# A change to a kernel

A Trainium2 kernel in raw Bass. Each change is traced through the code before it is run; then its result is given, and at the end why.

## The inputs

The reference program's inputs, by name, type and shape:

~~~text
x: float32 [2, 1024, 256]
cond_1024: float32 [2, 256]
L0_cond_Wx: float32 [256, 1024]
L0_cond_Wh: float32 [256, 1024]
L0_cond_b: float32 [1024]
L1_cond_W_router: float32 [8, 512]
L1_cond_router_bias: float32 [8]
L1_cond_s_w1: float32 [2, 512, 256]
L1_cond_s_w3: float32 [2, 512, 256]
L1_cond_s_w2: float32 [2, 256, 512]
L1_cond_r_w1: float32 [8, 256, 256]
L1_cond_r_w2: float32 [8, 256, 256]
~~~

## The kernel

This version passes the check below.

~~~python
from contextlib import ExitStack
import numpy as np
import concourse.bass as bass
from concourse import mybir
ALU = mybir.AluOpType
ACT = mybir.ActivationFunctionType
F32 = mybir.dt.float32
F16 = mybir.dt.float16
U32 = mybir.dt.uint32
AX = mybir.AxisListType
RMAX = bass.bass_isa.ReduceOp.max
P = 128
B, T, D = 2, 1024, 256
KC = D // P
H4 = 4 * D
MC = H4 // P
HC = KC * B
GATES = MC * B
GI, FG, OG = 4 * B, 2 * B, 2 * B
PARTS = 3
NTOK = B * T
BANK = 512
TS = 64
TT = TS * B
NT = T // TS
HS = 8
PIECES = TS // HS
NE = 8
FSH = 1024
NQ = FSH // P
HR = 256
RC = HR // P
S0 = 2.0 ** 20
F_OF, GI_OF, O_OF, C_OF = 1, 2, 3, 4
LOGITS = 1
LT = 3
UP1 = {3 * q + 2: q for q in range(NQ)}
UP3 = {3 * q + 3: q for q in range(NQ)}
DOWN_SH = {3 * q + 4: q for q in range(NQ)}
SPREAD = {26: 0, 29: 1, 42: 2, 47: 3}
ROUTED = (27, 30, 34, 38, 43, 48, 52, 56)
UP_R0 = {s: e for e, s in enumerate(ROUTED)}
UP_R1 = {s + 1: e for e, s in enumerate(ROUTED)}
GATE0 = {s + 2: e for e, s in enumerate(ROUTED)}
GATE1 = {s + 3: e for e, s in enumerate(ROUTED)}
DOWN_R0 = {s + 2: e for e, s in enumerate(ROUTED[1:] + (ROUTED[-1] + 2,))}
DOWN_R1 = {s + 1: e for s, e in DOWN_R0.items()}
LAST = max(DOWN_R1)
TERMS = ((0, 0), (0, 1), (1, 0))
PIECES_XW = [(m, c, j) for m in range(MC) for c in range(KC) for j in range(len(TERMS))]
XW = {0: PIECES_XW[:6], 1: PIECES_XW[6:10]}
XW.update({2 + i: [p] for i, p in enumerate(PIECES_XW[10:])})
XW_END = {s: p[-1][0] for s, p in XW.items() if p[-1][1:] == (KC - 1, len(TERMS) - 1)}
STAGE_AT = 6
def cond_resid_kernel(nc, xT, condT, wx, wh, bT, wr, rb, sw1, sw3, sw2, rw1, rw2, eye, iota, outT):
    with ExitStack() as ctx:
        def sb(name, shape, dt=F32):
            return ctx.enter_context(nc.sbuf_tensor(name, shape, dt))
        def sem(name):
            return ctx.enter_context(nc.semaphore(name))
        def bank(name, n=1):
            return ctx.enter_context(nc.psum_tensor(name, [P, n * BANK], F32))
        gates = bank("gates", 3)
        state, up_sh, up_rt, acc_lg, xw_next = (bank(n) for n in ("state", "up_sh", "up_rt", "acc_lg", "xw_next"))
        gi_ps = gates[:, BANK - PARTS * GI:BANK]
        f_ps = gates[:, BANK:BANK + PARTS * FG]
        o_ps = gates[:, 2 * BANK:2 * BANK + PARTS * OG]
        gif_xw = gates[:, BANK - PARTS * GI:BANK + PARTS * FG].rearrange("p (m j b) -> p m j b", j=PARTS, b=B)[:, :, 2, :]
        o_xw = o_ps.rearrange("p (m j b) -> p m j b", j=PARTS, b=B)[:, :, 2, :]
        gi_sum = gates[:, 0:GI]
        f_sum = gates[:, 2 * BANK - FG:2 * BANK]
        o_sum = gates[:, 3 * BANK - OG:3 * BANK]
        cs = state[:, 0:HC * 3].rearrange("p (c j) -> p c j", j=3)
        a1, a3 = up_sh[:, 0:TT], up_rt[:, 0:TT]
        acc = acc_lg[:, 0:KC * TT]
        logits = acc_lg[:, KC * TT:KC * TT + NE]
        gb_ps = [up_sh[:, j * TT:(j + 1) * TT] for j in range(4)]
        x_sb = sb("x_sb", [P, KC, NTOK + 2 * TT])
        xw = sb("xw", [P, (T + TS) * GATES])
        cond_sb = sb("cond_sb", [P, HC])
        wx_sb = sb("wx_sb", [P, KC, H4])
        wh_sb = sb("wh_sb", [P, KC, H4])
        wh_hi = sb("wh_hi", [P, KC, H4], F16)
        wh_lo = sb("wh_lo", [P, KC, H4], F16)
        wx_part = [sb("wx_hi", [P, KC, H4], F16), sb("wx_lo", [P, KC, H4], F16)]
        x_scaled = sb("x_scaled", [P, KC, TT])
        x_part = [sb("x_hi", [P, KC, TT], F16), sb("x_lo", [P, KC, TT], F16)]
        b_sb = sb("b_sb", [P, MC])
        b_scaled = sb("b_scaled", [P, MC])
        wr_sb = sb("wr_sb", [P, 2 * KC, NE])
        rb_sb = sb("rb_sb", [P, NE])
        sw1_sb = sb("sw1_sb", [P, KC, FSH])
        sw3_sb = sb("sw3_sb", [P, KC, FSH])
        sw2_sb = sb("sw2_sb", [P, NQ, D])
        rw1_sb = sb("rw1_sb", [P, KC, NE * HR])
        rw2_sb = sb("rw2_sb", [P, NE * RC, D])
        eye_sb = sb("eye_sb", [P, P])
        iota_sb = sb("iota_sb", [P, NE])
        wmax = sb("wmax", [P, 3])
        wtop = sb("wtop", [P, 3])
        sc = sb("sc", [P, 8])
        half_p, inv_p = sc[:, 0:1], sc[:, 1:2]
        scale = sb("scale", [P, 5, 3])
        tops, s_wh, s_wx, s_xin = scale[:, 0, :], scale[:, 4, 0:1], scale[:, 4, 1:2], scale[:, 4, 2:3]
        wh_g, xw_scale = sb("wh_g", [P, 1]), sb("xw_scale", [P, 2])
        half_p4 = sb("half_p4", [P, OG])
        hw0 = sb("hw0", [P, GATES])
        hh = sb("hh", [P, KC, 2, B], F16)
        h32 = sb("h32", [P, 2, HS, HC])
        seeds = sb("seeds", [P, 2, HS, GATES])
        fac_add = sb("fac_add", [P, 2, HC, 3])
        fac, addend = fac_add[:, 0, :, :], fac_add[:, 1, :, :]
        gi_out = fac_add[:].rearrange("p a c j -> p (a c j)")[:, 2:2 + 2 * (HC * 3 - 1)].rearrange(
            "p (a z) -> p a z", a=2)[:, :, 0:HC * 3 - 2:3]
        tf = sb("tf", [P, FG])
        tc = sb("tc", [P, HC])
        c_now = sb("c_now", [P, HC])
        to = sb("to", [P, OG])
        to1 = sb("to1", [P, OG])
        cexp = sb("cexp", [P, KC, TT])
        h_part = sb("h_part", [P, 2, KC, HS * B])
        x_new = sb("x_new", [P, KC, TT])
        xt = sb("xt", [P, KC, TT])
        rt = sb("rt", [P, 10, NE])
        m8 = sb("m8", [P, 8])
        i8 = sb("i8", [P, 8], U32)
        if8 = sb("if8", [P, 8])
        den = sb("den", [P, 6])
        gfull = sb("gfull", [P, NE])
        th = sb("th", [P, TT])
        uu = sb("uu", [P, TT])
        hid_sh = sb("hid_sh", [P, TT])
        ge = sb("ge", [P, RC, TT])
        hid_rt = sb("hid_rt", [P, 2, RC, TT])
        osb = sb("osb", [P, KC, TT])
        s_lw, s_xw0, s_x = sem("wh_loaded"), sem("wx_loaded"), sem("x_loaded")
        s_in, s_mw = sem("router_loaded"), sem("moe_weights_loaded")
        s_scale, s_hi, s_lo = sem("scales_ready"), sem("weights_hi_ready"), sem("weights_lo_ready")
        s_parts, s_xpart = sem("next_x_scaled"), sem("next_x_in_parts")
        s_link, s_own = sem("vector_setup_step"), sem("vector_step_done")
        s_setup = sem("vector_setup_done")
        s_top = sem("max_over_partitions")
        s_xwp0, s_xwc0 = sem("first_xw_product"), sem("first_xw_copied")
        s_hhi, s_hlo = sem("h_hi_ready"), sem("h_lo_ready")
        s_mul, s_sum, s_tanh = sem("f_gi_o_multiplied"), sem("f_gi_o_c_summed"), sem("f_gi_o_c_tanh")
        s_piece, s_staged, s_added = sem("piece_of_steps_done"), sem("piece_staged"), sem("h_added_to_x")
        s_xt = sem("tile_copied")
        s_xwp, s_xwe = sem("xw_product"), sem("xw_copied")
        s_lg, s_lc, s_lt = sem("logits"), sem("logits_clamped"), sem("logits_tanh")
        s_chain = sem("vector_router_step")
        s_gate, s_gb = sem("gates_ready"), sem("gates_spread")
        s_up, s_up3, s_act = sem("up_for_scalar"), sem("up_w3_done"), sem("activated")
        s_u, s_hs, s_hr = sem("silu_product"), sem("shared_hidden_ready"), sem("routed_hidden_ready")
        s_dn = sem("mixture_summed")
        s_fin, s_st, s_free = sem("tile_finished"), sem("tile_stored"), sem("output_buffer_free")
        def take_back(eng, s, n):
            eng.wait_ge(s, n)
            eng.sem_inc(s, -n)
        block = ctx.enter_context(nc.Block())
        @block.sync
        def _(sp):
            for dst, src in ((wh_sb[:], wh), (cond_sb[:], condT)):
                sp.dma_start(dst, src).then_inc(s_lw, 16)
            for dst, src in ((wx_sb[:], wx), (b_sb[:], bT)):
                sp.dma_start(dst, src).then_inc(s_xw0, 16)
            sp.dma_start(x_sb[:, :, 0:NTOK], xT).then_inc(s_x, 16)
            for dst, src in ((wr_sb[:], wr), (rb_sb[:], rb), (iota_sb[:], iota), (eye_sb[:], eye)):
                sp.dma_start(dst, src).then_inc(s_in, 16)
            for dst, src in ((sw1_sb, sw1), (sw3_sb, sw3), (sw2_sb, sw2), (rw1_sb, rw1), (rw2_sb, rw2)):
                sp.dma_start(dst[:], src).then_inc(s_mw, 16)
            with sp.Fori(0, NT + 1) as n:
                sp.sem_inc(s_free, 1)
                take_back(sp, s_fin, KC)
                sp.dma_start(outT[:, :, bass.ds(n * TT, TT)], osb[:]).then_inc(s_st, 16)
                take_back(sp, s_st, 16)
        @block.gpsimd
        def _(pool):
            g = nc.gpsimd
            g.memset(x_sb[:, :, NTOK:NTOK + 2 * TT], 0.0).then_inc(s_added, 1)
            g.memset(xt[:], 0.0).then_inc(s_xt, 1)
            pool.wait_ge(s_setup, 3)
            g.partition_all_reduce(wtop[:], wmax[:], P, RMAX).then_inc(s_top, 1)
            pool.wait_ge(s_xwc0, MC + 1)
            g.tensor_copy(seeds[:, 0, :, :].rearrange("p s g -> p (s g)"), xw[:, GATES:(HS + 1) * GATES]).then_inc(s_staged, 1)
            take_back(pool, s_added, 1)
            def split(at):
                g.tensor_tensor(x_scaled[:], x_sb[:, :, at], s_xin.rearrange("p (k t) -> p k t", k=1).broadcast_to([P, KC, TT]),
                                ALU.mult).then_inc(s_parts, 1)
                pool.wait_ge(s_parts, 1)
                g.tensor_copy(x_part[0][:], x_scaled[:]).then_inc(s_parts, 1)
                take_back(pool, s_parts, 2)
                g.tensor_tensor(x_part[1][:], x_scaled[:], x_part[0][:], ALU.subtract).then_inc(s_xpart, 1)
            split(slice(TT, 2 * TT))
            with pool.Fori(0, NT) as it:
                for q in range(PIECES):
                    pool.wait_ge(s_piece, 2 * q + 1)
                    g.tensor_copy(seeds[:, (q + 1) % 2, :, :].rearrange("p s g -> p (s g)"),
                                  xw[:, bass.ds(it * (TS * GATES) + ((q + 1) * HS + 1) * GATES, HS * GATES)]).then_inc(s_staged, 1)
                    if q == PIECES - 1:
                        split(bass.ds((it + 2) * TT, TT))
                    pool.wait_ge(s_piece, 2 * q + 2)
                    g.tensor_tensor(h_part[:, q % 2].rearrange("p k (s b) -> p k s b", b=B),
                                    h32[:, q % 2, :, :].rearrange("p s (k b) -> p k s b", b=B),
                                    inv_p.rearrange("p (k s b) -> p k s b", k=1, s=1).broadcast_to([P, KC, HS, B]),
                                    ALU.mult).then_inc(s_added, 1)
                    pool.wait_ge(s_added, 2 * q + 1)
                    g.tensor_tensor(x_new[:, :, q * HS * B:(q + 1) * HS * B], h_part[:, q % 2],
                                    x_sb[:, :, bass.ds(it * TT + q * HS * B, HS * B)], ALU.add).then_inc(s_added, 1)
                pool.wait_ge(s_added, 2 * PIECES)
                g.tensor_copy(xt[:], x_new[:]).then_inc(s_xt, 1)
                take_back(pool, s_piece, 2 * PIECES)
                take_back(pool, s_added, 2 * PIECES)
        @block.scalar
        def _(act):
            activation = nc.scalar.activation
            nc.scalar.preload_act_table(ACT.Gelu)
            act.wait_ge(s_scale, 1)
            for dst, src, by in ((wh_hi[:, :, 0:D], wh_sb[:, :, 0:D], wh_g[:]), (wh_hi[:, :, D:H4], wh_sb[:, :, D:H4], s_wh),
                                 (wx_part[0][:], wx_sb[:], s_wx)):
                activation(dst, src, ACT.Identity, scale=by).then_inc(s_hi, 1)
            def mixture(s, xw_at=None):
                if s == LT:
                    act.wait_ge(s_lc, 1)
                    activation(rt[:, 1, :], rt[:, 0, :], ACT.Tanh, scale=-1.0 / 64).then_inc(s_lt, 1)
                if s in UP1:
                    act.wait_ge(s_up, UP1[s] + 1)
                    activation(th[:], a1, ACT.Tanh, scale=0.5).then_inc(s_act, 1)
                if s in XW_END and xw_at is not None:
                    m = XW_END[s]
                    act.wait_ge(s_xwp, m + 1)
                    activation(xw_at[:, :, m * B:(m + 1) * B], xw_next[:, 0:TT].rearrange("p (t b) -> p t b", b=B), ACT.Identity,
                               bias=b_scaled[:, m:m + 1], scale=xw_scale[:, 0:1] if m < KC else xw_scale[:, 1:2]).then_inc(s_xwe, 1)
                if s in UP_R1:
                    act.wait_ge(s_up, NQ + UP_R1[s] + 1)
                    activation(ge[:], up_rt[:, 0:RC * TT].rearrange("p (c t) -> p c t", c=RC), ACT.Gelu).then_inc(s_act, 1)
            with act.Fori(0, NT) as it:
                xw_at = xw[:, bass.ds((it + 1) * (TS * GATES), TS * GATES)].rearrange("p (t g) -> p t g", g=GATES)
                for s in range(TS):
                    act.wait_ge(s_sum, 4 * s + F_OF)
                    activation(tf[:], f_sum, ACT.Tanh, scale=0.5 / S0).then_inc(s_tanh, 1)
                    act.wait_ge(s_sum, 4 * s + GI_OF)
                    activation(gi_out, gi_sum.rearrange("p (g c) -> p g c", g=2), ACT.Tanh, scale=0.5 / S0).then_inc(s_tanh, 1)
                    act.wait_ge(s_sum, 4 * s + O_OF)
                    activation(to[:], o_sum, ACT.Tanh, scale=0.5 / S0).then_inc(s_tanh, 1)
                    act.wait_ge(s_sum, 4 * s + C_OF)
                    activation(tc[:], cs[:, :, 2], ACT.Tanh, scale=0.5).then_inc(s_tanh, 1)
                    mixture(s, xw_at)
                take_back(act, s_sum, 4 * TS)
                take_back(act, s_up, NQ + NE)
                take_back(act, s_xwp, MC)
                take_back(act, s_lc, 1)
            for s in range(LAST + 1):
                mixture(s)
        @block.vector
        def _(dve):
            v = nc.vector
            done = [0]
            def link(ins):
                done[0] += 1
                ins.then_inc(s_link, 1)
                dve.wait_ge(s_link, done[0])
            for j, (src, loaded, n) in enumerate(((wh_sb[:], s_lw, 32), (wx_sb[:], s_xw0, 32), (x_sb[:, :, 0:NTOK], s_x, 16))):
                dve.wait_ge(loaded, n)
                v.tensor_reduce(wmax[:, j:j + 1], src, AX.XY, ALU.max, apply_absolute_value=True).then_inc(s_setup, 1)
            dve.wait_ge(s_top, 1)
            link(v.tensor_scalar(tops, wtop[:], 2.0 ** -40, None, ALU.max))
            link(v.tensor_scalar(scale[:, 0, 2:3], scale[:, 0, 2:3], 1.0, None, ALU.add))
            link(v.tensor_scalar(scale[:, 1, :].bitcast(U32), tops.bitcast(U32), 0x7F800000, None, ALU.bitwise_and))
            link(v.reciprocal(scale[:, 2, :], scale[:, 1, :]))
            link(v.tensor_scalar(scale[:, 3, :], scale[:, 2, :], 2.0 ** 13, None, ALU.mult))
            link(v.tensor_copy(scale[:, 4, :], scale[:, 3, :]))
            link(v.tensor_scalar(s_wh, scale[:, 3, 0:1], S0, S0 / 2.0 ** 15, ALU.min, ALU.max))
            v.tensor_scalar(wh_g[:], s_wh, 2.0, None, ALU.mult).then_inc(s_scale, 1)
            link(v.tensor_scalar(inv_p, s_wh, 1.0 / S0, None, ALU.mult))
            link(v.reciprocal(sc[:, 2:3], inv_p))
            link(v.tensor_scalar(half_p, sc[:, 2:3], 0.5, None, ALU.mult))
            link(v.tensor_copy(half_p4[:], half_p.broadcast_to([P, OG])))
            link(v.tensor_tensor(sc[:, 3:4], s_wx, s_xin, ALU.mult))
            link(v.reciprocal(sc[:, 4:5], sc[:, 3:4]))
            link(v.tensor_scalar(xw_scale[:, 0:1], sc[:, 4:5], 2.0 * S0, None, ALU.mult))
            link(v.tensor_scalar(xw_scale[:, 1:2], sc[:, 4:5], S0, None, ALU.mult))
            for j, (dst, src, by, hi) in enumerate(((wh_lo[:, :, 0:D], wh_sb[:, :, 0:D], wh_g[:], wh_hi[:, :, 0:D]),
                                                    (wh_lo[:, :, D:H4], wh_sb[:, :, D:H4], s_wh, wh_hi[:, :, D:H4]),
                                                    (wx_part[1][:], wx_sb[:], s_wx, wx_part[0][:]))):
                dve.wait_ge(s_hi, j + 1)
                v.scalar_tensor_tensor(dst, src, by, hi, ALU.mult, ALU.subtract).then_inc(s_lo, 1)
            for m in range(MC):
                dve.wait_ge(s_xwp0, m + 1)
                v.tensor_scalar(xw[:, 0:TS * GATES].rearrange("p (t g) -> p t g", g=GATES)[:, :, m * B:(m + 1) * B],
                                (up_sh, up_rt)[m % 2][:, 0:TT].rearrange("p (t b) -> p t b", b=B),
                                b_sb[:, m:m + 1], S0 * (2.0 if m < KC else 1.0), ALU.add, ALU.mult).then_inc(s_xwc0, 1)
            link(v.tensor_scalar(b_scaled[:, 0:KC], b_sb[:, 0:KC], 2.0 * S0, None, ALU.mult))
            link(v.tensor_scalar(b_scaled[:, KC:MC], b_sb[:, KC:MC], S0, None, ALU.mult))
            dve.wait_ge(s_xwp0, MC + 1)
            dve.wait_ge(s_xwc0, MC)
            link(v.tensor_scalar(hw0[:], acc_lg[:, 0:GATES], S0, None, ALU.mult))
            link(v.tensor_scalar(hw0[:, 0:HC], hw0[:, 0:HC], 2.0, None, ALU.mult))
            v.tensor_tensor(xw[:, 0:GATES], xw[:, 0:GATES], hw0[:], ALU.add).then_inc(s_xwc0, 1)
            dve.wait_ge(s_xwc0, MC + 1)
            v.tensor_copy(gif_xw, xw[:, 0:GI + FG].rearrange("p (m b) -> p m b", b=B))
            v.tensor_copy(o_xw, xw[:, GI + FG:GATES].rearrange("p (m b) -> p m b", b=B))
            link(v.memset(fac_add[:], 1.0))
            link(v.memset(fac[:, :, 0], 0.0))
            link(v.memset(c_now[:], 0.0))
            link(v.tensor_copy(cexp[:].rearrange("p k (t b) -> p k t b", b=B),
                               cond_sb[:].rearrange("p (k o b) -> p k o b", k=KC, o=1).broadcast_to([P, KC, TS, B])))
            link(v.memset(x_new[:], 0.0))
            v.memset(hh[:], 0.0).then_inc(s_hhi, 1)
            v.memset(hw0[:], 0.0).then_inc(s_hlo, 1)
            lg, nl, e, num, dn, sg, mask, t0, t1, t2 = (rt[:, j, :] for j in range(10))
            total, guarded, inverse, weight, share, half = (den[:, j:j + 1] for j in range(6))
            def mixture(s, ch):
                def chain(ins):
                    ch[0] += 1
                    ins.then_inc(s_chain, 1)
                def chained():
                    dve.wait_ge(s_chain, ch[0])
                if s == LOGITS:
                    dve.wait_ge(s_lg, 1)
                    v.tensor_scalar(lg, logits, 80.0, -80.0, ALU.min, ALU.max).then_inc(s_lc, 1)
                if s == 4:
                    dve.wait_ge(s_lt, 1)
                    chain(v.tensor_scalar(num, nl, 1.0, None, ALU.add))
                    chain(v.tensor_scalar(dn, nl, -1.0, 1.0, ALU.mult, ALU.add))
                    chained()
                    chain(v.reciprocal(t0, dn))
                if s == 5:
                    chained()
                    chain(v.tensor_tensor(e, num, t0, ALU.mult))
                    chained()
                    chain(v.tensor_tensor(t0, e, e, ALU.mult))
                if s in (7, 8):
                    chained()
                    chain(v.tensor_tensor(e, t0, t0, ALU.mult))
                    chained()
                    chain(v.tensor_tensor(t0, e, e, ALU.mult))
                if s == 10:
                    chained()
                    chain(v.tensor_scalar(t1, t0, 1.0, None, ALU.add))
                    chained()
                    chain(v.reciprocal(sg, t1))
                if s == 11:
                    chained()
                    chain(v.tensor_tensor(t0, sg, rb_sb[:], ALU.add))
                    chained()
                    chain(v.max(m8[:], t0))
                if s == 13:
                    chained()
                    chain(v.max_index(i8[:], m8[:], t0))
                    chained()
                    chain(v.tensor_copy(if8[:], i8[:]))
                if s == 14:
                    chained()
                    chain(v.tensor_scalar(t1, iota_sb[:], if8[:, 0:1], None, ALU.is_equal))
                    chained()
                    chain(v.scalar_tensor_tensor(mask, iota_sb[:], if8[:, 1:2], t1, ALU.is_equal, ALU.add))
                if s == 16:
                    chained()
                    chain(v.tensor_tensor(t0, sg, mask, ALU.mult))
                    chained()
                    chain(v.tensor_reduce(total, t0, AX.X, ALU.add))
                if s == 17:
                    chained()
                    chain(v.tensor_scalar(guarded, total, 1e-9, None, ALU.add))
                    chain(v.tensor_scalar(share, total, 1e-9, 0.25, ALU.is_gt, ALU.mult))
                    chain(v.tensor_scalar(half, total, 1e-9, 0.125, ALU.is_le, ALU.mult))
                if s == 19:
                    chained()
                    chain(v.reciprocal(inverse, guarded))
                    chain(v.tensor_scalar(t1, mask, half, None, ALU.mult))
                if s == 20:
                    chained()
                    chain(v.tensor_tensor(weight, inverse, share, ALU.mult))
                    chained()
                    v.scalar_tensor_tensor(gfull[:], t0, weight, t1, ALU.mult, ALU.add).then_inc(s_gate, 1)
                if s in UP3:
                    q = UP3[s]
                    dve.wait_ge(s_act, q + 1)
                    v.scalar_tensor_tensor(uu[:], th[:], 1.0, a1, ALU.add, ALU.mult).then_inc(s_u, 1)
                    dve.wait_ge(s_up3, q + 1)
                    dve.wait_ge(s_u, q + 1)
                    v.scalar_tensor_tensor(hid_sh[:], uu[:], 1.0 / 16, a3, ALU.mult, ALU.mult).then_inc(s_hs, 1)
                for step, half_of in ((GATE0, 0), (GATE1, 1)):
                    if s in step:
                        ex = step[s]
                        if ex == 0 and half_of == 0:
                            dve.wait_ge(s_gb, 1)
                        dve.wait_ge(s_act, NQ + ex + 1)
                        v.tensor_tensor(hid_rt[:, ex % 2, half_of, :], ge[:, half_of, :], gb_ps[ex % 4], ALU.mult).then_inc(s_hr, 1)
                if s == LAST:
                    dve.wait_ge(s_dn, 1)
                    dve.wait_ge(s_free, 1)
                if s in (LAST, LAST + 1):
                    k = s - LAST
                    v.tensor_tensor(osb[:, k, :], acc[:, k * TT:(k + 1) * TT], xt[:, k, :], ALU.add).then_inc(s_fin, 1)
            def parts(ps):
                return ps.rearrange("p (m j b) -> p m b j", j=PARTS, b=B)
            with dve.Fori(0, NT):
                ch = [0]
                for s in range(TS):
                    piece, at = s // HS, s % HS
                    dve.wait_ge(s_mul, 3 * s + F_OF)
                    v.tensor_reduce(f_sum.rearrange("p (m b) -> p m b", b=B), parts(f_ps), AX.X, ALU.add).then_inc(s_sum, 1)
                    dve.wait_ge(s_mul, 3 * s + GI_OF)
                    v.tensor_reduce(gi_sum.rearrange("p (m b) -> p m b", b=B), parts(gi_ps), AX.X, ALU.add).then_inc(s_sum, 1)
                    dve.wait_ge(s_tanh, 4 * s + F_OF)
                    v.scalar_tensor_tensor(addend[:, :, 2], tf[:], 1.0, c_now[:], ALU.add, ALU.mult).then_inc(s_own, 1)
                    dve.wait_ge(s_mul, 3 * s + O_OF)
                    v.tensor_reduce(o_sum.rearrange("p (m b) -> p m b", b=B), parts(o_ps), AX.X, ALU.add).then_inc(s_sum, 1)
                    dve.wait_ge(s_tanh, 4 * s + GI_OF)
                    dve.wait_ge(s_own, 3 * s + 1)
                    v.tensor_tensor_scan(cs.rearrange("p c j -> p (c j)"), fac.rearrange("p c j -> p (c j)"),
                                         addend.rearrange("p c j -> p (c j)"), 0.0, ALU.mult, ALU.add).then_inc(s_sum, 1)
                    if at == 0:
                        dve.wait_ge(s_staged, piece + 1)
                    v.tensor_copy(gif_xw, seeds[:, piece % 2, at, 0:GI + FG].rearrange("p (m b) -> p m b", b=B))
                    dve.wait_ge(s_tanh, 4 * s + O_OF)
                    v.scalar_tensor_tensor(to1[:], to[:], 1.0, half_p4[:], ALU.add, ALU.mult).then_inc(s_own, 1)
                    v.tensor_copy(o_xw, seeds[:, piece % 2, at, GI + FG:GATES].rearrange("p (m b) -> p m b", b=B))
                    dve.wait_ge(s_tanh, 4 * s + C_OF)
                    dve.wait_ge(s_own, 3 * s + 2)
                    ht = to1[:].rearrange("p (k b) -> p k b", b=B), tc[:].rearrange("p (k b) -> p k b", b=B)
                    v.tensor_tensor(hh[:, :, 0, :], *ht, ALU.mult).then_inc(s_hhi, 1)
                    h_now = h32[:, piece % 2, at, :]
                    v.tensor_tensor(h_now, to1[:], tc[:], ALU.mult).then_inc(s_own, 1)
                    ins = v.tensor_scalar(c_now[:], cs[:, :, 2], 0.5, None, ALU.mult)
                    if at in (STAGE_AT, HS - 1):
                        ins.then_inc(s_piece, 1)
                    dve.wait_ge(s_own, 3 * s + 3)
                    v.tensor_tensor(hh[:, :, 1, :], h_now.rearrange("p (k b) -> p k b", b=B), hh[:, :, 0, :],
                                    ALU.subtract).then_inc(s_hlo, 1)
                    mixture(s, ch)
                take_back(dve, s_mul, 3 * TS)
                take_back(dve, s_tanh, 4 * TS)
                take_back(dve, s_own, 3 * TS)
                take_back(dve, s_staged, PIECES)
                take_back(dve, s_chain, ch[0])
                for sem_, n in ((s_lg, 1), (s_lt, 1), (s_act, NQ + NE), (s_up3, NQ), (s_u, NQ), (s_dn, 1), (s_free, 1), (s_gb, 1)):
                    take_back(dve, sem_, n)
            ch = [0]
            for s in range(LAST + 2):
                mixture(s, ch)
        @block.tensor
        def _(pe):
            mm = nc.tensor.matmul
            def low(ps, m0, n):
                for j in range(n):
                    for c in range(KC):
                        at = (j * PARTS + 1) * B
                        mm(ps[:, at:at + B], wh_lo[:, c, (m0 + j) * P:(m0 + j + 1) * P], hh[:, c, 0, :],
                           start=(j == 0 and c == 0), stop=False, skip_group_check=True)
            def high(ps, m0, n):
                for j in range(n):
                    for c in range(KC):
                        at = j * PARTS * B
                        last = mm(ps[:, at:at + 2 * B], wh_hi[:, c, (m0 + j) * P:(m0 + j + 1) * P], hh[:, c, :, :],
                                  start=False, stop=True, skip_group_check=True)
                return last
            def product(ps, w, at):
                for c in range(KC):
                    last = mm(ps, w[:, c, at:at + P], xt[:, c, :], start=(c == 0), stop=(c == KC - 1))
                return last
            def down(w, hid, first, last):
                for k in range(KC):
                    ins = mm(acc[:, k * TT:(k + 1) * TT], w[:, k * P:(k + 1) * P], hid, start=(first and k == 0), stop=last,
                             skip_group_check=True)
                return ins
            def mixture(s, with_xw):
                if s == LOGITS:
                    take_back(pe, s_xt, 1)
                    pe.wait_ge(s_in, 16 * 4)
                    for c in range(KC):
                        mm(logits, xt[:, c, :], wr_sb[:, c, :], start=(c == 0), stop=False)
                    for c in range(KC):
                        last = mm(logits, cexp[:, c, :], wr_sb[:, KC + c, :], start=False, stop=(c == KC - 1))
                    last.then_inc(s_lg, 1)
                    pe.wait_ge(s_mw, 16 * 5)
                if s in UP1:
                    q = UP1[s]
                    if q >= 1:
                        pe.wait_ge(s_hs, q)
                    product(a1, sw1_sb, q * P).then_inc(s_up, 1)
                if s in UP3:
                    q = UP3[s]
                    product(a3, sw3_sb, q * P).then_inc(s_up3, 1)
                if s in DOWN_SH:
                    q = DOWN_SH[s]
                    pe.wait_ge(s_hs, q + 1)
                    down(sw2_sb[:, q, :], hid_sh[:], q == 0, False)
                if s in SPREAD:
                    first = 2 * SPREAD[s]
                    if first == 0:
                        take_back(pe, s_gate, 1)
                    if first >= 4:
                        pe.wait_ge(s_hr, RC * max(e + 1 for e, at in enumerate(ROUTED) if at < s))
                    for ex in (first, first + 1):
                        last = mm(gb_ps[ex % 4], gfull[:, ex:ex + 1].broadcast_to([P, P]), eye_sb[:], start=True, stop=True)
                    if first == 2:
                        last.then_inc(s_gb, 1)
                if s in UP_R0:
                    ex = UP_R0[s]
                    if ex >= 1:
                        pe.wait_ge(s_hr, RC * ex)
                    product(up_rt[:, 0:TT], rw1_sb, ex * HR)
                if s in UP_R1:
                    ex = UP_R1[s]
                    product(up_rt[:, TT:2 * TT], rw1_sb, ex * HR + P).then_inc(s_up, 1)
                for step, half_of in ((DOWN_R0, 0), (DOWN_R1, 1)):
                    if s in step:
                        ex = step[s]
                        pe.wait_ge(s_hr, RC * ex + half_of + 1)
                        last = down(rw2_sb[:, ex * RC + half_of, :], hid_rt[:, ex % 2, half_of, :], False, s == LAST)
                        if s == LAST:
                            last.then_inc(s_dn, 1)
                if with_xw:
                    if s == 0:
                        take_back(pe, s_xpart, 1)
                    for m, c, j in XW.get(s, []):
                        first, final = (c, j) == (0, 0), (c, j) == (KC - 1, len(TERMS) - 1)
                        if first and m >= 1:
                            pe.wait_ge(s_xwe, m)
                        of_w, of_x = TERMS[j]
                        last = mm(xw_next[:, 0:TT], wx_part[of_w][:, c, m * P:(m + 1) * P], x_part[of_x][:, c, :],
                                  start=first, stop=final)
                        if final:
                            last.then_inc(s_xwp, 1)
            pe.wait_ge(s_xw0, 32)
            pe.wait_ge(s_x, 16)
            for m in range(MC):
                if m >= 2:
                    pe.wait_ge(s_xwc0, m - 1)
                for c in range(KC):
                    last = mm((up_sh, up_rt)[m % 2][:, 0:TT], wx_sb[:, c, m * P:(m + 1) * P], x_sb[:, c, 0:TT],
                              start=(c == 0), stop=(c == KC - 1))
                last.then_inc(s_xwp0, 1)
            pe.wait_ge(s_lw, 32)
            for m in range(MC):
                for c in range(KC):
                    last = mm(acc_lg[:, m * B:(m + 1) * B], wh_sb[:, c, m * P:(m + 1) * P],
                              cond_sb[:, c * B:(c + 1) * B], start=(c == 0), stop=(c == KC - 1))
            last.then_inc(s_xwp0, 1)
            pe.wait_ge(s_lo, 3)
            with pe.Fori(0, NT):
                for s in range(TS):
                    pe.wait_ge(s_hhi, s + 1)
                    low(f_ps, 4, 2)
                    low(gi_ps, 0, 4)
                    pe.wait_ge(s_hlo, s + 1)
                    high(f_ps, 4, 2).then_inc(s_mul, 1)
                    high(gi_ps, 0, 4).then_inc(s_mul, 1)
                    low(o_ps, 6, 2)
                    high(o_ps, 6, 2).then_inc(s_mul, 1)
                    mixture(s, True)
                take_back(pe, s_hhi, TS)
                take_back(pe, s_hlo, TS)
                take_back(pe, s_xwe, MC)
                take_back(pe, s_hs, NQ)
                take_back(pe, s_hr, RC * NE)
            for s in range(LAST + 1):
                mixture(s, False)
def kernel(x, cond_1024, L0_cond_Wx, L0_cond_Wh, L0_cond_b, L1_cond_W_router, L1_cond_router_bias,
           L1_cond_s_w1, L1_cond_s_w3, L1_cond_s_w2, L1_cond_r_w1, L1_cond_r_w2):
    import concourse.bacc as bacc
    from concourse.bass_utils import run_bass_kernel_spmd
    def rows(a):
        a = np.asarray(a)
        return np.ascontiguousarray(a.reshape(a.shape[0] // P, P, -1).transpose(1, 0, 2))
    def gate_order(a):
        a = np.asarray(a)
        return np.concatenate([a[..., 3 * D:], a[..., :3 * D]], axis=-1)
    s_w1, s_w3, s_w2, r_w1, r_w2 = (np.asarray(a) for a in (L1_cond_s_w1, L1_cond_s_w3, L1_cond_s_w2, L1_cond_r_w1, L1_cond_r_w2))
    arrays = {
        "xT": rows(np.asarray(x).transpose(2, 1, 0).reshape(D, NTOK)),
        "condT": rows(np.asarray(cond_1024).T).reshape(P, HC),
        "wx": rows(gate_order(L0_cond_Wx)),
        "wh": rows(gate_order(L0_cond_Wh)),
        "bT": np.ascontiguousarray(gate_order(L0_cond_b).reshape(MC, P).T),
        "wr": rows(np.asarray(L1_cond_W_router).T),
        "rb": np.ascontiguousarray(np.broadcast_to(np.asarray(L1_cond_router_bias), (P, NE))),
        "sw1": rows(s_w1.reshape(FSH, D).T),
        "sw3": rows(s_w3.reshape(FSH, D).T),
        "sw2": rows(s_w2.transpose(0, 2, 1).reshape(FSH, D)),
        "rw1": rows(r_w1.reshape(NE * HR, D).T),
        "rw2": rows(r_w2.transpose(0, 2, 1).reshape(NE * HR, D)),
        "eye": np.eye(P, dtype=np.float32),
        "iota": np.ascontiguousarray(np.broadcast_to(np.arange(NE, dtype=np.float32), (P, NE))),
    }
    nc = bacc.Bacc("TRN2", target_bir_lowering=False, num_devices=1)
    args = [nc.dram_tensor(n, a.shape, mybir.dt.from_np(a.dtype), kind="ExternalInput").ap() for n, a in arrays.items()]
    args.append(nc.dram_tensor("outT", (P, KC, TT + NTOK), F32, kind="ExternalOutput").ap())
    cond_resid_kernel(nc, *args)
    r = run_bass_kernel_spmd(nc, [arrays], core_ids=[0])
    got = r.results[0]["outT"][:, :, TT:]
    return np.ascontiguousarray(got.transpose(1, 0, 2).reshape(D, T, B).transpose(2, 1, 0))
~~~

## The check

Each version is built for the chip and then run in the instruction-level simulator with its race detector on. The run must end, and the outputs must be finite and agree with the reference within bounds. A version can fail by a data race, a semaphore race, a deadlock, NaN or inf, wrong values, a read of memory that it has not written, or a refusal by the build. The simulator fills memory that was never written with NaN and refuses most reads of bytes that still belong to an earlier tile. The race detector takes semaphore waits and drains, with what follows from them, as order. Queue order serves between TensorE's matmuls and transposes, except in the row-tile case below; on another engine it does not order a compute instruction's write after an earlier compute instruction's read, whatever the distance. It also counts as data races, when nothing orders them, two engines on one PSUM bank and 32-partition quadrant, reads included; two matmuls from different row tiles of one tiling mode into one bank and quadrant; and two Pool instructions in which different Q7 cores both read or both write the same 16 partitions, the cores being counted from each operand's start partition. A wait on an engine's compute instruction covers its earlier compute instructions. Most reads of SBUF or PSUM bytes last written under another tensor's name are refused, padding included.

## Change 1, to the kernel above

~~~diff
--- before.py
+++ after.py
@@ -36,21 +36,23 @@
 LT = 3
 UP1 = {3 * q + 2: q for q in range(NQ)}
 UP3 = {3 * q + 3: q for q in range(NQ)}
-DOWN_SH = {3 * q + 4: q for q in range(NQ)}
-SPREAD = {26: 0, 29: 1, 42: 2, 47: 3}
-ROUTED = (27, 30, 34, 38, 43, 48, 52, 56)
+SILU = {3 * q + 3: q for q in range(NQ)}
+TIMES = {3 * q + 4: q for q in range(NQ)}
+DOWN_SH = {3 * q + 7 if q < NQ - 1 else 3 * q + 8: q for q in range(NQ)}
+SPREAD = {26: 0, 34: 1, 43: 2, 48: 3}
+ROUTED = (27, 30, 35, 39, 44, 49, 53, 57)
 UP_R0 = {s: e for e, s in enumerate(ROUTED)}
 UP_R1 = {s + 1: e for e, s in enumerate(ROUTED)}
-GATE0 = {s + 2: e for e, s in enumerate(ROUTED)}
-GATE1 = {s + 3: e for e, s in enumerate(ROUTED)}
+GATE = {s + 2: e for e, s in enumerate(ROUTED)}
 DOWN_R0 = {s + 2: e for e, s in enumerate(ROUTED[1:] + (ROUTED[-1] + 2,))}
 DOWN_R1 = {s + 1: e for s, e in DOWN_R0.items()}
 LAST = max(DOWN_R1)
 TERMS = ((0, 0), (0, 1), (1, 0))
 PIECES_XW = [(m, c, j) for m in range(MC) for c in range(KC) for j in range(len(TERMS))]
-XW = {0: PIECES_XW[:6], 1: PIECES_XW[6:10]}
-XW.update({2 + i: [p] for i, p in enumerate(PIECES_XW[10:])})
+XW = {0: PIECES_XW[:6]}
+XW.update({1 + i: [p] for i, p in enumerate(PIECES_XW[6:])})
 XW_END = {s: p[-1][0] for s, p in XW.items() if p[-1][1:] == (KC - 1, len(TERMS) - 1)}
+SPLIT_AT = 5
 STAGE_AT = 6
 def cond_resid_kernel(nc, xT, condT, wx, wh, bT, wr, rb, sw1, sw3, sw2, rw1, rw2, eye, iota, outT):
     with ExitStack() as ctx:
@@ -117,6 +119,7 @@
         c_now = sb("c_now", [P, HC])
         to = sb("to", [P, OG])
         to1 = sb("to1", [P, OG])
+        tpart = sb("tpart", [P, NE])
         cexp = sb("cexp", [P, KC, TT])
         h_part = sb("h_part", [P, 2, KC, HS * B])
         x_new = sb("x_new", [P, KC, TT])
@@ -129,7 +132,7 @@
         gfull = sb("gfull", [P, NE])
         th = sb("th", [P, TT])
         uu = sb("uu", [P, TT])
-        hid_sh = sb("hid_sh", [P, TT])
+        hid_sh = sb("hid_sh", [P, 2, TT])
         ge = sb("ge", [P, RC, TT])
         hid_rt = sb("hid_rt", [P, 2, RC, TT])
         osb = sb("osb", [P, KC, TT])
@@ -146,11 +149,12 @@
         s_piece, s_staged, s_added = sem("piece_of_steps_done"), sem("piece_staged"), sem("h_added_to_x")
         s_xt = sem("tile_copied")
         s_xwp, s_xwe = sem("xw_product"), sem("xw_copied")
+        s_cond = sem("cond_spread")
         s_lg, s_lc, s_lt = sem("logits"), sem("logits_clamped"), sem("logits_tanh")
         s_chain = sem("vector_router_step")
-        s_gate, s_gb = sem("gates_ready"), sem("gates_spread")
+        s_gate = sem("gates_ready")
         s_up, s_up3, s_act = sem("up_for_scalar"), sem("up_w3_done"), sem("activated")
-        s_u, s_hs, s_hr = sem("silu_product"), sem("shared_hidden_ready"), sem("routed_hidden_ready")
+        s_hs, s_hr = sem("shared_hidden_step"), sem("routed_hidden_ready")
         s_dn = sem("mixture_summed")
         s_fin, s_st, s_free = sem("tile_finished"), sem("tile_stored"), sem("output_buffer_free")
         def take_back(eng, s, n):
@@ -170,7 +174,7 @@
                 sp.dma_start(dst[:], src).then_inc(s_mw, 16)
             with sp.Fori(0, NT + 1) as n:
                 sp.sem_inc(s_free, 1)
-                take_back(sp, s_fin, KC)
+                take_back(sp, s_fin, 1)
                 sp.dma_start(outT[:, :, bass.ds(n * TT, TT)], osb[:]).then_inc(s_st, 16)
                 take_back(sp, s_st, 16)
         @block.gpsimd
@@ -196,7 +200,7 @@
                     pool.wait_ge(s_piece, 2 * q + 1)
                     g.tensor_copy(seeds[:, (q + 1) % 2, :, :].rearrange("p s g -> p (s g)"),
                                   xw[:, bass.ds(it * (TS * GATES) + ((q + 1) * HS + 1) * GATES, HS * GATES)]).then_inc(s_staged, 1)
-                    if q == PIECES - 1:
+                    if q == SPLIT_AT:
                         split(bass.ds((it + 2) * TT, TT))
                     pool.wait_ge(s_piece, 2 * q + 2)
                     g.tensor_tensor(h_part[:, q % 2].rearrange("p k (s b) -> p k s b", b=B),
@@ -302,9 +306,11 @@
             link(v.memset(fac_add[:], 1.0))
             link(v.memset(fac[:, :, 0], 0.0))
             link(v.memset(c_now[:], 0.0))
-            link(v.tensor_copy(cexp[:].rearrange("p k (t b) -> p k t b", b=B),
-                               cond_sb[:].rearrange("p (k o b) -> p k o b", k=KC, o=1).broadcast_to([P, KC, TS, B])))
+            v.tensor_copy(cexp[:].rearrange("p k (t b) -> p k t b", b=B),
+                          cond_sb[:].rearrange("p (k o b) -> p k o b", k=KC, o=1).broadcast_to([P, KC, TS, B])).then_inc(s_cond, 1)
             link(v.memset(x_new[:], 0.0))
+            take_back(dve, s_lg, 1)
+            link(v.tensor_copy(tpart[:], logits))
             v.memset(hh[:], 0.0).then_inc(s_hhi, 1)
             v.memset(hw0[:], 0.0).then_inc(s_hlo, 1)
             lg, nl, e, num, dn, sg, mask, t0, t1, t2 = (rt[:, j, :] for j in range(10))
@@ -316,83 +322,78 @@
                 def chained():
                     dve.wait_ge(s_chain, ch[0])
                 if s == LOGITS:
-                    dve.wait_ge(s_lg, 1)
-                    v.tensor_scalar(lg, logits, 80.0, -80.0, ALU.min, ALU.max).then_inc(s_lc, 1)
+                    take_back(dve, s_lg, 1)
+                    chain(v.tensor_tensor(t0, logits, tpart[:], ALU.add))
+                    chained()
+                    v.tensor_scalar(lg, t0, 80.0, -80.0, ALU.min, ALU.max).then_inc(s_lc, 1)
                 if s == 4:
-                    dve.wait_ge(s_lt, 1)
+                    take_back(dve, s_lt, 1)
                     chain(v.tensor_scalar(num, nl, 1.0, None, ALU.add))
                     chain(v.tensor_scalar(dn, nl, -1.0, 1.0, ALU.mult, ALU.add))
+                elif s in (5, 7, 8, 10, 11, 13, 14, 16, 17, 19, 20):
                     chained()
-                    chain(v.reciprocal(t0, dn))
                 if s == 5:
-                    chained()
                     chain(v.tensor_tensor(e, num, t0, ALU.mult))
-                    chained()
-                    chain(v.tensor_tensor(t0, e, e, ALU.mult))
                 if s in (7, 8):
-                    chained()
                     chain(v.tensor_tensor(e, t0, t0, ALU.mult))
-                    chained()
-                    chain(v.tensor_tensor(t0, e, e, ALU.mult))
                 if s == 10:
-                    chained()
                     chain(v.tensor_scalar(t1, t0, 1.0, None, ALU.add))
-                    chained()
-                    chain(v.reciprocal(sg, t1))
                 if s == 11:
-                    chained()
                     chain(v.tensor_tensor(t0, sg, rb_sb[:], ALU.add))
-                    chained()
-                    chain(v.max(m8[:], t0))
                 if s == 13:
-                    chained()
                     chain(v.max_index(i8[:], m8[:], t0))
-                    chained()
-                    chain(v.tensor_copy(if8[:], i8[:]))
                 if s == 14:
-                    chained()
                     chain(v.tensor_scalar(t1, iota_sb[:], if8[:, 0:1], None, ALU.is_equal))
-                    chained()
-                    chain(v.scalar_tensor_tensor(mask, iota_sb[:], if8[:, 1:2], t1, ALU.is_equal, ALU.add))
                 if s == 16:
-                    chained()
                     chain(v.tensor_tensor(t0, sg, mask, ALU.mult))
-                    chained()
-                    chain(v.tensor_reduce(total, t0, AX.X, ALU.add))
                 if s == 17:
-                    chained()
                     chain(v.tensor_scalar(guarded, total, 1e-9, None, ALU.add))
                     chain(v.tensor_scalar(share, total, 1e-9, 0.25, ALU.is_gt, ALU.mult))
                     chain(v.tensor_scalar(half, total, 1e-9, 0.125, ALU.is_le, ALU.mult))
                 if s == 19:
-                    chained()
                     chain(v.reciprocal(inverse, guarded))
                     chain(v.tensor_scalar(t1, mask, half, None, ALU.mult))
                 if s == 20:
+                    chain(v.tensor_tensor(weight, inverse, share, ALU.mult))
+                if s in SILU:
+                    q = SILU[s]
+                    dve.wait_ge(s_act, q + 1)
+                    v.scalar_tensor_tensor(uu[:], th[:], 1.0, a1, ALU.add, ALU.mult).then_inc(s_hs, 1)
+                if s in TIMES:
+                    q = TIMES[s]
+                    dve.wait_ge(s_up3, q + 1)
+                    v.scalar_tensor_tensor(hid_sh[:, q % 2, :], uu[:], 1.0 / 16, a3, ALU.mult, ALU.mult).then_inc(s_hs, 1)
+                if s in GATE:
+                    ex = GATE[s]
+                    dve.wait_ge(s_act, NQ + ex + 1)
+                    v.tensor_tensor(hid_rt[:, ex % 2, :, :], ge[:], gb_ps[ex % 4].rearrange("p (c t) -> p c t", c=1).broadcast_to(
+                        [P, RC, TT]), ALU.mult).then_inc(s_hr, 1)
+                if s in (4, 5, 7, 8, 10, 11, 13, 14, 16, 20):
                     chained()
-                    chain(v.tensor_tensor(weight, inverse, share, ALU.mult))
-                    chained()
+                if s == 4:
+                    chain(v.reciprocal(t0, dn))
+                if s in (5, 7, 8):
+                    chain(v.tensor_tensor(t0, e, e, ALU.mult))
+                if s == 10:
+                    chain(v.reciprocal(sg, t1))
+                if s == 11:
+                    chain(v.max(m8[:], t0))
+                if s == 13:
+                    chain(v.tensor_copy(if8[:], i8[:]))
+                if s == 14:
+                    chain(v.scalar_tensor_tensor(mask, iota_sb[:], if8[:, 1:2], t1, ALU.is_equal, ALU.add))
+                if s == 16:
+                    chain(v.tensor_reduce(total, t0, AX.X, ALU.add))
+                if s == 20:
                     v.scalar_tensor_tensor(gfull[:], t0, weight, t1, ALU.mult, ALU.add).then_inc(s_gate, 1)
-                if s in UP3:
-                    q = UP3[s]
-                    dve.wait_ge(s_act, q + 1)
-                    v.scalar_tensor_tensor(uu[:], th[:], 1.0, a1, ALU.add, ALU.mult).then_inc(s_u, 1)
-                    dve.wait_ge(s_up3, q + 1)
-                    dve.wait_ge(s_u, q + 1)
-                    v.scalar_tensor_tensor(hid_sh[:], uu[:], 1.0 / 16, a3, ALU.mult, ALU.mult).then_inc(s_hs, 1)
-                for step, half_of in ((GATE0, 0), (GATE1, 1)):
-                    if s in step:
-                        ex = step[s]
-                        if ex == 0 and half_of == 0:
-                            dve.wait_ge(s_gb, 1)
-                        dve.wait_ge(s_act, NQ + ex + 1)
-                        v.tensor_tensor(hid_rt[:, ex % 2, half_of, :], ge[:, half_of, :], gb_ps[ex % 4], ALU.mult).then_inc(s_hr, 1)
+                    take_back(dve, s_chain, ch[0])
+                if s == LAST - 1:
+                    take_back(dve, s_act, NQ + NE)
+                    take_back(dve, s_up3, NQ)
                 if s == LAST:
-                    dve.wait_ge(s_dn, 1)
-                    dve.wait_ge(s_free, 1)
-                if s in (LAST, LAST + 1):
-                    k = s - LAST
-                    v.tensor_tensor(osb[:, k, :], acc[:, k * TT:(k + 1) * TT], xt[:, k, :], ALU.add).then_inc(s_fin, 1)
+                    take_back(dve, s_dn, 1)
+                    take_back(dve, s_free, 1)
+                    v.tensor_tensor(osb[:], acc.rearrange("p (k t) -> p k t", k=KC), xt[:], ALU.add).then_inc(s_fin, 1)
             def parts(ps):
                 return ps.rearrange("p (m j b) -> p m b j", j=PARTS, b=B)
             with dve.Fori(0, NT):
@@ -434,11 +435,8 @@
                 take_back(dve, s_tanh, 4 * TS)
                 take_back(dve, s_own, 3 * TS)
                 take_back(dve, s_staged, PIECES)
-                take_back(dve, s_chain, ch[0])
-                for sem_, n in ((s_lg, 1), (s_lt, 1), (s_act, NQ + NE), (s_up3, NQ), (s_u, NQ), (s_dn, 1), (s_free, 1), (s_gb, 1)):
-                    take_back(dve, sem_, n)
             ch = [0]
-            for s in range(LAST + 2):
+            for s in range(LAST + 1):
                 mixture(s, ch)
         @block.tensor
         def _(pe):
@@ -468,39 +466,39 @@
             def mixture(s, with_xw):
                 if s == LOGITS:
                     take_back(pe, s_xt, 1)
-                    pe.wait_ge(s_in, 16 * 4)
                     for c in range(KC):
-                        mm(logits, xt[:, c, :], wr_sb[:, c, :], start=(c == 0), stop=False)
-                    for c in range(KC):
-                        last = mm(logits, cexp[:, c, :], wr_sb[:, KC + c, :], start=False, stop=(c == KC - 1))
+                        last = mm(logits, xt[:, c, :], wr_sb[:, c, :], start=(c == 0), stop=(c == KC - 1))
                     last.then_inc(s_lg, 1)
                     pe.wait_ge(s_mw, 16 * 5)
                 if s in UP1:
                     q = UP1[s]
                     if q >= 1:
-                        pe.wait_ge(s_hs, q)
+                        pe.wait_ge(s_hs, 2 * q - 1)
                     product(a1, sw1_sb, q * P).then_inc(s_up, 1)
                 if s in UP3:
                     q = UP3[s]
+                    if q >= 1:
+                        pe.wait_ge(s_hs, 2 * q)
                     product(a3, sw3_sb, q * P).then_inc(s_up3, 1)
                 if s in DOWN_SH:
                     q = DOWN_SH[s]
-                    pe.wait_ge(s_hs, q + 1)
-                    down(sw2_sb[:, q, :], hid_sh[:], q == 0, False)
+                    pe.wait_ge(s_hs, 2 * q + 2)
+                    down(sw2_sb[:, q, :], hid_sh[:, q % 2, :], q == 0, False)
                 if s in SPREAD:
                     first = 2 * SPREAD[s]
                     if first == 0:
                         take_back(pe, s_gate, 1)
-                    if first >= 4:
-                        pe.wait_ge(s_hr, RC * max(e + 1 for e, at in enumerate(ROUTED) if at < s))
+                        pe.wait_ge(s_hs, 2 * NQ - 1)
+                    else:
+                        pe.wait_ge(s_hr, max(e + 1 for e, at in enumerate(ROUTED) if at < s))
                     for ex in (first, first + 1):
-                        last = mm(gb_ps[ex % 4], gfull[:, ex:ex + 1].broadcast_to([P, P]), eye_sb[:], start=True, stop=True)
-                    if first == 2:
-                        last.then_inc(s_gb, 1)
+                        mm(gb_ps[ex % 4], gfull[:, ex:ex + 1].broadcast_to([P, P]), eye_sb[:], start=True, stop=True)
                 if s in UP_R0:
                     ex = UP_R0[s]
                     if ex >= 1:
-                        pe.wait_ge(s_hr, RC * ex)
+                        pe.wait_ge(s_hr, ex)
+                    else:
+                        pe.wait_ge(s_hs, 2 * NQ)
                     product(up_rt[:, 0:TT], rw1_sb, ex * HR)
                 if s in UP_R1:
                     ex = UP_R1[s]
@@ -508,7 +506,7 @@
                 for step, half_of in ((DOWN_R0, 0), (DOWN_R1, 1)):
                     if s in step:
                         ex = step[s]
-                        pe.wait_ge(s_hr, RC * ex + half_of + 1)
+                        pe.wait_ge(s_hr, ex + 1)
                         last = down(rw2_sb[:, ex * RC + half_of, :], hid_rt[:, ex % 2, half_of, :], False, s == LAST)
                         if s == LAST:
                             last.then_inc(s_dn, 1)
@@ -539,6 +537,11 @@
                     last = mm(acc_lg[:, m * B:(m + 1) * B], wh_sb[:, c, m * P:(m + 1) * P],
                               cond_sb[:, c * B:(c + 1) * B], start=(c == 0), stop=(c == KC - 1))
             last.then_inc(s_xwp0, 1)
+            pe.wait_ge(s_in, 16 * 4)
+            pe.wait_ge(s_cond, 1)
+            for c in range(KC):
+                last = mm(logits, cexp[:, c, :], wr_sb[:, KC + c, :], start=(c == 0), stop=(c == KC - 1))
+            last.then_inc(s_lg, 1)
             pe.wait_ge(s_lo, 3)
             with pe.Fori(0, NT):
                 for s in range(TS):
@@ -554,8 +557,8 @@
                 take_back(pe, s_hhi, TS)
                 take_back(pe, s_hlo, TS)
                 take_back(pe, s_xwe, MC)
-                take_back(pe, s_hs, NQ)
-                take_back(pe, s_hr, RC * NE)
+                take_back(pe, s_hs, 2 * NQ)
+                take_back(pe, s_hr, NE)
             for s in range(LAST + 1):
                 mixture(s, False)
 def kernel(x, cond_1024, L0_cond_Wx, L0_cond_Wh, L0_cond_b, L1_cond_W_router, L1_cond_router_bias,
~~~

### Trace

1. Hunks in order.
- Tables: SILU at 3q+3, TIMES at 3q+4, DOWN_SH at 3q+7 (q=7: 32), SPREAD {26,34,43,48}, ROUTED (27,30,35,39,44,49,53,57), one GATE at s+2, XW respread, SPLIT_AT=5.
- Buffers: `tpart` [P,NE] added; `hid_sh` becomes two slots.
- Semaphores: `s_cond` added; `s_gb` and `s_u` removed; `s_hs` now counts two per q, `s_hr` one per expert.
- Sync: `take_back(sp, s_fin, 1)`. Pool: split moves from q=7 to q=5.
- Vector setup: cexp signals `s_cond`; `tpart` is copied from `logits`.
- Vector mixture: second links of the router chain move behind SILU/TIMES/GATE; semaphores are taken back inside the mixture.
- Tensor: the logits' condition half moves to setup; waits are renumbered.

2. XW. PIECES_XW has 8*2*3 = 48 entries. Slot 0 holds six (m=0), slots 1..42 one each. m=1 ends at entry 11, slot 6; m=7 at entry 47, slot 42. XW_END is {0:0, 6:1, 12:2, ... 42:7}. The Tensor wait `s_xwe >= m` comes at the first piece of m, slots 1, 7, ..., 37. Scalar copies m=0 in mixture(0), after its four tanh calls, and Tensor at slot 1 waits for it. Tensor needs nothing later than slot 0 for it, so no cycle. x_part is last read at slot 42 by entry 47.

3. Split at q=5. The Pool waits `s_piece >= 11`, signalled by the Vector at step 5*8+6 = 46. Does x_part get overwritten while Tensor reads it? Tensor's last read is in mixture(42). The Vector's step 46 waits on `s_mul` of step 46, whose matmuls follow mixture(45) on the Tensor queue; a wait on an engine's compute instruction covers its earlier compute instructions. Closed: x_part reads precede. The x read is tile it+2, at most index 17, and x_sb has NTOK + 2*TT columns, so 18 tiles: in bounds. `s_xpart` is raised once; Tensor's take_back at slot 0 of the previous pass precedes by the same chain. x_scaled and s_parts are Pool's own: the copy waits `s_parts>=1`, the take-back waits 2. The next split's x_scaled write after the earlier subtract's read is followed by what order? The subtract's `s_xpart` was waited on by Tensor, whose later matmuls lead to step 46; ordered. The take-back of 2 needs both earlier increments, so s_parts is 0 at the next split.

4. Pool seeds at q=5 and after read xw. At q=7 the read is xw offset (8*8+1)*GATES on, so the next tile's row 1..8. Those rows are written by Scalar at slots up to 42 (m=7). Does Pool at q=7 (s_piece>=15, step 62) follow Scalar's slot 42 copy? The Vector's step 62 waits on s_tanh for step 62, after Scalar's mixture(42) in queue; the wait covers it. Row 8*8 alone (at q=6: offset (7*8+1)=57 rows, rows 57..64) includes row 64, the next tile's row 0. Pool at q=6 waits s_piece>=13, step 54, which is after slot 42. Good. At q=5, rows 49..56 belong to the present tile. Good.

5. The initial cond logits. Tensor waits `s_in` 64 and `s_cond` 1, then writes `logits` in acc_lg columns 256..263, bank acc_lg. Another access to that bank: the Vector reads `acc_lg[:, 0:GATES]` (hw0) after `s_xwp0 >= MC+1`. Is that read ordered before the new matmuls? The link after hw0 waits, then later the Vector issues cexp with s_cond; the increment follows the linked hw0 read. Ordered. Cexp is not linked, but s_cond is waited by Tensor. Deadlock check: Vector needs s_xwp0 MC+1, which Tensor gives before s_cond; Tensor needs s_cond before s_lg; Vector then takes s_lg. `s_lo` had been raised earlier by Vector. s_in needs the sync engine's DMAs, all issued without waiting. No cycle.

6. `take_back(dve, s_lg, 1)`: waits 1, then decrements on Vector. Tensor raises s_lg next at LOGITS slot 1 of the loop, after `s_hhi>=1` which the Vector increments after the take-back. Is the sem_inc(-1) ordered with it? It sits on the Vector queue ahead of the hh memset, and `link(v.tensor_copy(tpart...))` waits in between, so yes. In the loop: take_back at slot 1, the next increment is one pass later, ordered via s_hhi. Can the wait at slot 1 be met by the stale setup increment? It was subtracted before. Closed.

7. Bank conflict of the tpart read: Vector reads acc_lg; Tensor next writes acc_lg at slot 1 (logits), or DOWN at slot 1..? In mixture, DOWN_SH starts at 7. Tensor's slot 1 follows `s_hhi>=2`... even `s_hhi>=1` follows the linked tpart. Closed.

8. Start flags. In setup, `logits` start=True on c=0 clears the bank's bits in acc_lg; c=1 accumulates. In the loop, logits with xt start=True again clears the bank, then DOWN_SH q=0, k=0 start=True at slot 7 clears again, and k=1 finds bits clear and overwrites. Logits were read by Vector at slot 1 before slot 7? DOWN_SH[7]=0 waits `s_hs >= 2`, raised by the Vector's TIMES at slot 4, after the logits read at slot 1. A wait covers earlier ones. At slot 1, the previous tile's acc must have been read: LAST. ROUTED[-1]=57; DOWN_R0 keys: 32,37,41,46,51,55,59 for e=0..6, and 57+2+2=61 for e=7; DOWN_R1 keys 33,...,62. LAST=62. The final read of acc is by Vector at slot 62, before its step 63, whose s_hhi leads Tensor onward. Good.

9. DOWN_R0 order against hid_rt slots. e's hid_rt slot e%2 is written at GATE s+2: 29,32,37,41,46,51,55,59. DOWN_R0 for e at ROUTED[e+1]+2: e=0 at 32, 33. GATE for e=2 at slot 37 rewrites slot 0; Vector needs Tensor's read at slot 33 done: Vector at 37 waits `s_act >= NQ+3`, Scalar after `s_up` from Tensor's UP_R1 at slot 36, later than 33. Ordered. e=1 read at 37,38; GATE e=3 at 41, its UP_R1 at 40. Good. e=5: read at 55,56; GATE e=7 at 59, UP_R1 58. Good.

10. hid_sh slots. TIMES q at 3q+4 writes q%2; DOWN_SH q at 3q+7. TIMES q+2 at 3q+10. For q=5: down at 22, TIMES 7 at 25. q=6: down at 25, nothing after in the tile; q=7 at 32. TIMES q+2 waits `s_up3 >= q+3`, from UP3 at slot 3q+9, after the down at 3q+7. Good. Next tile's q=0 rewrites slot 0 and q=1 slot 1; ordered by later steps.

11. uu and th. SILU q at slot 3q+3 writes uu; TIMES q at 3q+4 reads it with only `s_up3 >= q+1`, not s_hs. Is uu's read-after-write on Vector ordered? Vector RAW needs a semaphore. What lies between: s_up3 for q is raised by UP3 on Tensor at slot 3q+3, which for q≥1 waits `s_hs >= 2q`, i.e. TIMES of q-1, not SILU q. But between slots 3q+3 and 3q+4 the Vector's main loop runs step 3q+4 and waits on `s_mul`, `s_tanh` and `s_own`. Does one of those cover SILU q? `s_own` for step s+1: first increment is addend, then `dve.wait_ge(s_own, 3(s+1)+1)`, on a Vector instruction issued after SILU. A wait on an engine's compute instruction covers its earlier compute instructions, so SILU is complete. Closed within the loop. In the final mixture after the loop, `for s in range(LAST + 1): mixture(s, ch)` has no main steps. There SILU q at slot 3q+3 and TIMES q at 3q+4 are neighbours with chain instructions between.

12. That epilogue, q by q. q=0: SILU at 3, `scalar_tensor_tensor(uu...)` raises s_hs to 1. Slot 4: `take_back(dve, s_lt, 1)`, chain num, chain dn, then TIMES 0: `wait s_up3 >= 1`, reads uu. Has anything waited on SILU 0 or a later Vector instruction? `chained()` at slot 4 comes after TIMES in code ("if s in (4, 5, ...): chained()" follows GATE). Tensor's UP3 at slot 3 for q=0 has no s_hs wait. s_lt comes from Scalar, which waits s_lc from slot 1, before SILU. So does s_up3=1 follow SILU 0? Tensor at UP3[3], q=0: `product(a3,...)`, preceded only by s_up slot 2. No. So in the epilogue, TIMES 0 reads uu with nothing ordering it after SILU 0's write.

13. Is the read a race under the check? The stated rule: "The race detector takes semaphore waits and drains, with what follows from them, as order. Queue order serves between TensorE instructions ...; on another engine it does not order a write after an earlier read". That sentence names write after read; read after write on Vector is covered by the Trainium skill's Vector page, which says the DRAIN does not make a same-engine read-after-write safe and that a semaphore (or one intervening op) removes staleness. An intervening op here, num and dn, would hide it on silicon but is not a wait. Does the detector count drains of the queue? The passing version carried `dve.wait_ge(s_u, q + 1)` immediately before that read, showing an author's need for it; the wait was removed.

14. Other epilogue cases. q=1: SILU at 6, slot 7 begins with `chained()`, covering only chain instructions up to slot 5, earlier than SILU 1; then e is chained, and TIMES 1 waits s_up3>=2. Tensor's UP3 q=1 at slot 6 waits s_hs>=2, TIMES 0. Again SILU 1 uncovered. q=2: SILU 9, TIMES 10, same. Later q=6 (21,22) and q=7 (24,25) have nothing between the two.

15. Does SILU read a1 against Tensor's bank up_sh? UP1 q waits `s_hs >= 2q-1`, SILU q-1: a1 read done. UP3 waits 2q, TIMES q-1: a3 read done. With s_hs as a shared counter, its order is SILU, TIMES alternating on one engine; wait values 2q-1 and 2q match. th: Scalar writes th q after s_up q+1, which follows that s_hs wait. Fine. SPREAD at 26 waits 15 = SILU 7 before writing up_sh. UP_R0 at 27 waits 16. Fine.

16. Gates. Slot 34 spread writes up_sh while Vector may read gb_ps: wait s_hr >= count of ROUTED before 34 = 2, both done; GATE 2 at 37 uses gb_ps[2] via UP_R1 at 36, after the spread. Slot 43 waits 4; slot 48 waits 5, rewriting gb_ps[2], [3], whose readers are experts 2, 3. Good.

17. Take-backs. s_act is taken at slot 61, after the last Scalar increment (58). In the epilogue s_hs, s_hr are waited afresh from zero; Tensor took 2*NQ and NE after slot 63, when no increments are due. s_up for Scalar is likewise taken. s_chain is taken to zero at slot 20 and `ch` is reset once per trace; the values restart consistently with the loop trip. But `take_back(dve, s_chain, ch[0])` waits all chain links, and gfull is not a chain. Next tile starts at ch=0. Good.

18. In-loop chain: t0 at slot 1 is written, then `chained()`. Slot 4's reciprocal t0 follows. WAR on rt by earlier reads: main-step waits cover in-loop; in the epilogue the `chained()` calls cover most of them; uu is the exposure. In addition, at epilogue TIMES q then SILU q+1 writes uu after reading: SILU q+1 waits s_act q+2, from Scalar, from s_up, from UP1 q+1 waiting s_hs 2q+1 = SILU q only. TIMES q at 3q+4 reads uu; SILU q+1 at 3q+6 rewrites uu, and UP1 q+1 at 3q+5 does not wait for TIMES q. On Vector, write after earlier read is not ordered by queue whatever the distance, unless a chained wait between covers it; for q=6, TIMES at 22, SILU 7 at 24, no chain link at 23 or 24 (slots after 20 have none). So uu is exposed both ways.

19. Weighing. Everything in the steady loop closes, since main steps wait on s_own between mixtures. The epilogue has no such waits, and uu's write, read and rewrite on Vector lack any semaphore after `s_u` was dropped. This is met on every schedule. Forecast: a data race on `uu` in the epilogue mixture.

Verdict before the run: it fails with a data race (chance of passing: 8 in 100).

### Result

The version failed with a data race.

~~~text
RaceCondition: Single-core race (core 0)
READ(uu) without proper synchronization with prior op WRITE(uu) which is DVE instruction #13184, but this READ is only synchronized with DVE instructions through #13183.
Prior Instruction I-2581 : DVE TensorScalarPtr wait:S[activated]>=1 out=[dt.float32@uu_set:[[128, 128], [1, 128]]] in=[dt.float32@th_set:[[128, 128], [1, 128]], 1, dt.float32@up_sh_set:[[512, 128], [1, 128]]] op0=AluOpType.add reverse0=False op1=AluOpType.mult reverse1=False apply_transpose=False is_tensor_scalar_addr=False is_scalar_tensor_tensor=True is_tensor_tensor_scan=False negate_second_output=False  update:S[shared_hidden_step]++1
Current Instruction I-2587 : DVE TensorScalarPtr wait:S[up_w3_done]>=1 out=[dt.float32@hid_sh_set:[[256, 128], [1, 128]]] in=[dt.float32@uu_set:[[128, 128], [1, 128]], 0.0625, dt.float32@up_rt_set:[[512, 128], [1, 128]]] op0=AluOpType.mult reverse0=False op1=AluOpType.mult reverse1=False apply_transpose=False is_tensor_scalar_addr=False is_scalar_tensor_tensor=True is_tensor_tensor_scan=False negate_second_output=False  update:S[shared_hidden_step]++1
~~~

## Trying a fix

Steps 12 and 18 found it: TIMES reads `uu` (I-2587) behind `up_w3_done` alone, unsynchronized with SILU's write (I-2581), DVE #13184, since `s_u` went. Waits on `s_hs` at `2 * q + 1`, and at `2 * q` before the next SILU, order both ways in the epilogue.

~~~diff
--- before.py
+++ after.py
@@ -358,8 +358,11 @@
                 if s in SILU:
                     q = SILU[s]
+                    if q >= 1:
+                        dve.wait_ge(s_hs, 2 * q)
                     dve.wait_ge(s_act, q + 1)
                     v.scalar_tensor_tensor(uu[:], th[:], 1.0, a1, ALU.add, ALU.mult).then_inc(s_hs, 1)
                 if s in TIMES:
                     q = TIMES[s]
+                    dve.wait_ge(s_hs, 2 * q + 1)
                     dve.wait_ge(s_up3, q + 1)
                     v.scalar_tensor_tensor(hid_sh[:, q % 2, :], uu[:], 1.0 / 16, a3, ALU.mult, ALU.mult).then_inc(s_hs, 1)
~~~

SILU q waits for 2q increments and TIMES q for 2q + 1, all issued earlier on Vector, so no cycle arises. Tensor takes 16 back long after slot 25, and the next SILU 0 follows that through `s_up` and `s_act`. The remaining risk is another epilogue hazard or a changed router result hidden behind the first fault; the chain, banks and `hid_rt` recount clean. Chance of passing: 88 in 100.

The patched version passed the check.

The pass confirms that the race on `uu` is gone, and no second fault showed. The patched version was not run on a chip. The patch cures the fault: both waits are real order. It keeps one slot of `uu`, so each SILU waits for the previous multiply; by the code only SILU 7 in the epilogue needed that wait. No run tested it alone. The code shows no other place to mend.

## Why change 1 failed

On Vector, queue order alone serves neither a read after a write nor a rewrite after a read; the check asks for a wait or a drain. Before the change `s_u` ordered the read, and UP1's wait on `s_hs` the rewrite. The Trainium skill's Vector page denies that the DRAIN makes such a read safe, though one intervening operation removed the staleness measured. `num` and `dn` intervene for q=0, nothing for q=6 and 7.

The trace in hindsight. The forecast was right, by the right cause. Steps 11 and 12 decided it: loop waits cover SILU, the epilogue's do not.

Step 1 ("q=7: 32") and step 10 ("q=7 at 32") are false: `3 * q + 8` gives 29. The slot conclusion stands, since no multiply follows in the tile.

Step 3 names the wrong pass in "slot 0 of the previous pass": the `s_xpart` increment that stands before a split is taken back at slot 0 of the same pass, long before step 46, so its order stands.

Step 19 is false in "write, read and rewrite on Vector lack any semaphore". For q=0 to 5 a `chained()` wait falls between the multiply and the next SILU and covers an instruction issued after the multiply; only SILU 7 after q=6 is exposed, the case that step 18 singled out. That second fault is in the code only, not in the message; the patched version's wait at `2 * q` closes it.

Step 11's "neighbours with chain instructions between" holds only for q=0 to 5; for q=6 and q=7 nothing stands between, as step 14 says.

The result settles step 13's doubt about Vector read after write.

To carry over. When a same-engine wait is dropped because the surrounding loop's other waits seem to cover it, walk the copy of the code that runs after the loop, where those waits are absent, and check each read and each rewrite of the buffer there.
